# A change to a kernel

A Trainium2 kernel in raw Bass. Each change is traced through the code before it is run; then its result is given, and at the end why.

## The inputs

From the reference program:

~~~python
kernel_name = 'mk_lm_tower_d1_tok_ids2048_r4_3f160b'
~~~

The reference program's inputs, by name, type and shape:

~~~text
x: int32 [16, 512]
L0_tok_embed_weight: float32 [8000, 512]
L0_tok_lora_A: float32 [8000, 16]
L0_tok_lora_B: float32 [16, 512]
L0_attn_W: float32 [512, 512]
L0_attn_target_W: float32 [512, 512]
L0_attn_delta_W: float32 [512, 512]
L0_ffn_weight: float32 [512, 512]
~~~

## The kernel

This version passes the check below. Lines that stand in the diff are not repeated here, as marked.

~~~python
from contextlib import ExitStack
import concourse.bass as bass
from concourse import mybir
P = 128
ALU = mybir.AluOpType
ACT = mybir.ActivationFunctionType
AX = mybir.AxisListType
F32 = mybir.dt.float32
F32R = mybir.dt.float32r
BF16 = mybir.dt.bfloat16
I32 = mybir.dt.int32
LORA_SCALING = 2.0
EPS = 1e-5
FP8_MAX = 448.0
FP8_BITS = 4
FP8_SUBNORMAL_STEP = 2.0**-9
LIFT = 2.0 ** (24 - FP8_BITS)
RASTER_FLOOR = 1.5 * 2.0**23 * FP8_SUBNORMAL_STEP
def token_tower(
    nc: bass.Bass,
    x: bass.AP,
    embed: bass.AP,
    lora_a: bass.AP,
    lora_b: bass.AP,
    attn_w: bass.AP,
    attn_delta: bass.AP,
    ffn_w: bass.AP,
    out: bass.AP,
):
    V, D = embed.shape
    R = lora_a.shape[1]
    KC = D // P
    x_flat = x.rearrange("b s -> (b s)")
    TILES = x_flat.shape[0] // P
    PAIRS = TILES // 2
    assert 8 * R == P
    x_dram = x_flat.rearrange("(p i) -> p i", i=TILES)
    out_dram = out.rearrange("b s d -> (b s) d").rearrange("(p i) d -> p i d", i=TILES)
    with ExitStack() as ctx:
        def sb(name, shape, dt=F32):
            return ctx.enter_context(nc.sbuf_tensor(name, shape, dt))
        def psum(name):
            return ctx.enter_context(nc.psum_tensor(name, [P, D], F32))
        def sem(name):
            return ctx.enter_context(nc.semaphore(name))
        ident = sb("ident", [P, P])
        neg_ident_r = sb("neg_ident_r", [P, P], F32R)
        ident_b = sb("ident_b", [P, P], BF16)
        neg_ident_b = sb("neg_ident_b", [P, P], BF16)
        minus_half = sb("minus_half", [P, 1])
        ones = sb("ones", [P, 2 * 2 * R])
        ids_raw = sb("ids_raw", [P, TILES], I32)
        ids_wrap = sb("ids_wrap", [P, TILES])
        ids_sum = sb("ids_sum", [P, TILES])
        ids = sb("ids", [P, TILES], I32)
        lora_b8 = sb("lora_b8", [P, D])
        lora_bh = sb("lora_bh", [P, D], F32R)
        lora_bs = sb("lora_bs", [P, D], F32R)
        wa_in = sb("wa_in", [P, KC, D])
        wd_in = sb("wd_in", [P, KC, D])
        wa_sum = sb("wa_sum", [P, KC])
        wf_in = sb("wf_in", [P, KC, D])
        wf_max = sb("wf_max", [P, KC * KC])
        wf_scale = sb("wf_scale", [P, KC * KC])
        wf_inv = sb("wf_inv", [P, KC * KC])
        wf_v = sb("wf_v", [P, KC, D])
        wf_abs = sb("wf_abs", [P, KC, D], BF16)
        wf_raster = sb("wf_raster", [P, KC, D], BF16)
        wf_t = sb("wf_t", [P, KC, D])
        wf_q = sb("wf_q", [P, KC, D])
        wf_deq = sb("wf_deq", [P, KC, D])
        wa_hi = sb("wa_hi", [P, KC, D], F32R)
        wa_lo = sb("wa_lo", [P, KC, D], F32R)
        wf_hi = sb("wf_hi", [P, KC, D], F32R)
        wf_lo = sb("wf_lo", [P, KC, D], F32R)
        ids_base = sb("ids_base", [P, 2], I32)
        ids_lora = sb("ids_lora", [P, 2], I32)
        base = [sb(f"base{u}", [P, D]) for u in range(2)]
# ... lines 79 to 85 stand in the diff
        rstd0 = [sb(f"rstd0_{u}", [P, 1]) for u in range(2)]
        hi_t = [sb(f"hi_t{u}", [P, KC, P], F32R) for u in range(2)]
        lo_t = [sb(f"lo_t{u}", [P, KC, P], F32R) for u in range(2)]
        h1 = [sb(f"h1_{u}", [P, D]) for u in range(2)]
        sum1 = [sb(f"sum1_{u}", [P, 1]) for u in range(2)]
        cen = sb("cen", [P, D])
        ssq1 = [sb(f"ssq1_{u}", [P, 1]) for u in range(2)]
        var1 = [sb(f"var1_{u}", [P, 1]) for u in range(2)]
        rstd1 = [sb(f"rstd1_{u}", [P, 1]) for u in range(2)]
        bmax = [sb(f"bmax{u}", [P, KC]) for u in range(2)]
        binv = sb("binv", [P, KC])
        v = sb("v", [P, D])
        v_abs = sb("v_abs", [P, D], BF16)
        raster = sb("raster", [P, D], BF16)
# ... lines 100 to 106 stand in the diff
        lora_ps = psum("lora_ps")
        ht_ps = psum("ht_ps")
        y_ps = psum("y_ps")
        qt_ps = psum("qt_ps")
        ffn_ps = [psum(f"ffn_ps{b}") for b in range(KC)]
        banks = [lora_ps, ht_ps, y_ps, qt_ps, *ffn_ps]
        ids_landed, attn_landed, ffn_landed, lorab_landed = map(
            sem, ("ids_landed", "attn_landed", "ffn_landed", "lorab_landed"))
        zeroed, neg_ready, consts_ready, ids_step, ids_ready = map(
            sem, ("zeroed", "neg_ready", "consts_ready", "ids_step", "ids_ready"))
        lorab_hi, lorab_ready = map(sem, ("lorab_hi", "lorab_ready"))
        wa_step, wa_centred, wf_step, wf_abs_ready, wf_deq_ready = map(
            sem, ("wa_step", "wa_centred", "wf_step", "wf_abs_ready", "wf_deq_ready"))
        w_turned, w_hi_ready, w_lo_ready = map(sem, ("w_turned", "w_hi_ready", "w_lo_ready"))
        base_landed = [sem(f"base_landed{u}") for u in range(2)]
        a_landed = sem("a_landed")
        ids_set, ids_lora_set = sem("ids_set"), sem("ids_lora_set")
        a_hi_ready, a_split_ready = sem("a_hi_ready"), sem("a_split_ready")
        at_turned, at_ready = sem("at_turned"), sem("at_ready")
        lora_ready, h0_ready, ssq0_ready, var0_ready, rstd0_ready = map(
            sem, ("lora_ready", "h0_ready", "ssq0_ready", "var0_ready", "rstd0_ready"))
        ht_ready, hi_ready, rest_ready, lo_ready, y_ready = map(
            sem, ("ht_ready", "hi_ready", "rest_ready", "lo_ready", "y_ready"))
        h1_ready, cen_ready, ssq1_ready, var1_ready, rstd1_ready = map(
            sem, ("h1_ready", "cen_ready", "ssq1_ready", "var1_ready", "rstd1_ready"))
        bmax_ready, binv_ready, v_ready, v_abs_ready, raster_ready, bscale_ready = map(
# ... lines 133 to 161 stand in the diff
            sp.dma_start(ids_raw[:], x_dram).then_inc(ids_landed, 16)
            for g in range(P // R):
                sp.dma_start(lora_b8[g * R:(g + 1) * R, :], lora_b).then_inc(lorab_landed, 16)
            sp.dma_start(wa_in[:], attn_w.rearrange("(c p) k -> p c k", p=P)).then_inc(attn_landed, 16)
            sp.dma_start(wd_in[:], attn_delta.rearrange("(c p) k -> p c k", p=P)).then_inc(attn_landed, 16)
            sp.dma_start(wf_in[:], ffn_w.rearrange("(c p) k -> p c k", p=P)).then_inc(ffn_landed, 16)
# ... lines 168 to 176 stand in the diff
        @block.gpsimd
        def _(pool):
            n = 0
            for t, fill in ((ident, 1.0), (ident_b, 1.0), (neg_ident_b, -1.0)):
                n += 1
                pool.memset(t[:], 0.0).then_inc(zeroed, 1)
                pool.wait_ge(zeroed, n)
                if t is ident:
                    pool.affine_select(out=neg_ident_r[:], in_=ident[:], compare_op=ALU.not_equal, fill=-1.0, base=0,
                                       pattern=[[-1, P]], channel_multiplier=1).then_inc(neg_ready, 1)
                    pool.wait_ge(neg_ready, 1)
                pool.affine_select(out=t[:], in_=t[:], compare_op=ALU.not_equal, fill=fill, base=0,
                                   pattern=[[-1, P]], channel_multiplier=1).then_inc(consts_ready, 1)
            pool.memset(minus_half[:], -0.5).then_inc(consts_ready, 1)
            pool.memset(ones[:], 1.0).then_inc(consts_ready, 1)
            pool.wait_ge(consts_ready, 5)
# ... lines 193 to 243 stand in the diff
        def _(act):
            def hi_of_weight(n, hi, c):
                act.wait_ge(w_turned, n + 1)
                act.activation(hi[:, c, :], banks[n][:], ACT.Copy, scale=1.0 / D if n < KC else 1.0)\
                   .then_inc(w_hi_ready, 1)
            for c in range(KC):
                hi_of_weight(c, wa_hi, c)
# ... lines 251 to 297 stand in the diff
                    act.activation(wf_abs[:], wf_v[:], ACT.Abs, scale=LIFT).then_inc(wf_abs_ready, 1)
                    for c in range(KC):
                        hi_of_weight(KC + c, wf_hi, c)
            steps(act, step, before)
        @block.tensor
        def _(pe):
            pe.wait_ge(consts_ready, 5)
            def turn_weight(ready, w, first):
                pe.wait_ge(ready, 1)
                for c in range(KC):
                    for o in range(KC):
                        last = pe.transpose(banks[first + c][:, o * P:(o + 1) * P], w[:, o, c * P:(c + 1) * P], ident[:])
                    last.then_inc(w_turned, 1)
            turn_weight(wa_centred, wa_in, 0)
            def step(k, u):
# ... lines 313 to 339 stand in the diff
                    for c in range(KC):
                        cs = slice(c * P, (c + 1) * P)
                        pe.matmul(qt_ps[:, cs], raster[:, cs], neg_ident_b[:], start=True, stop=False)
# ... lines 343 to 365 stand in the diff
                            wait(pe, qt_ready, t + 1)
                        else:
                            wait(pe, added[b], t)
                        pe.matmul(ffn_ps[b][:], q_t[:, b, :], wf_hi[:, b, :], start=True, stop=False)
                        pe.matmul(ffn_ps[b][:], q_t[:, b, :], wf_lo[:, b, :], start=False, stop=True)\
                          .then_inc(ffn_ready[b], 1)
            def before(i):
                if i == FIRST:
                    pe.wait_ge(w_lo_ready, KC)
                    pe.wait_ge(lorab_ready, 1)
                if i == 0:
                    turn_weight(wf_deq_ready, wf_deq, KC)
                if i == 1:
                    pe.wait_ge(w_lo_ready, 2 * KC)
            steps(pe, step, before)
        @block.vector
        def _(dve):
            dve.wait_ge(ids_landed, 16)
            dve.tensor_scalar(ids_wrap[:], ids_raw[:], 0.0, float(V), ALU.is_lt, ALU.mult).then_inc(ids_step, 1)
            dve.wait_ge(ids_step, 1)
            dve.tensor_tensor(ids_sum[:], ids_raw[:], ids_wrap[:], ALU.add).then_inc(ids_step, 1)
            dve.wait_ge(ids_step, 2)
            dve.tensor_scalar(ids[:], ids_sum[:], float(V - 1), 0.0, ALU.min, ALU.max).then_inc(ids_ready, 1)
            dve.wait_ge(lorab_landed, 16 * (P // R))
            dve.tensor_scalar(lora_bh[:], lora_b8[:], LORA_SCALING, None, ALU.mult).then_inc(lorab_hi, 1)
            dve.wait_ge(lorab_hi, 1)
            for g in range(4):
                rows = slice(32 * g, 32 * (g + 1))
                if g % 2 == 0:
                    last = dve.tensor_copy(lora_bs[rows, :], lora_bh[rows, :].bitcast(F32))
                else:
                    last = dve.scalar_tensor_tensor(out=lora_bs[rows, :], in0=lora_b8[rows, :], scalar=LORA_SCALING,
                                                    in1=lora_bh[rows, :].bitcast(F32), op0=ALU.mult,
                                                    op1=ALU.subtract)
            last.then_inc(lorab_ready, 1)
            dve.wait_ge(attn_landed, 32)
            dve.tensor_tensor(wd_in[:], wa_in[:], wd_in[:], ALU.add).then_inc(wa_step, 1)
            dve.wait_ge(wa_step, 1)
            dve.tensor_reduce(wa_sum[:], wd_in[:], AX.X, ALU.add).then_inc(wa_step, 1)
            dve.wait_ge(wa_step, 2)
            for c in range(KC):
                last = dve.tensor_scalar(wa_in[:, c, :], wd_in[:, c, :], float(D), wa_sum[:, c:c + 1],
                                         ALU.mult, ALU.subtract)
            last.then_inc(wa_centred, 1)
            def lo_of_weight(n, hi, lo, c):
                dve.wait_ge(w_hi_ready, n + 1)
                dve.scalar_tensor_tensor(out=lo[:, c, :], in0=banks[n][:], scalar=1.0 / D if n < KC else 1.0,
                                         in1=hi[:, c, :].bitcast(F32), op0=ALU.mult, op1=ALU.subtract)\
                   .then_inc(w_lo_ready, 1)
            for c in range(KC):
                lo_of_weight(c, wa_hi, wa_lo, c)
            def blocks(t):
                return t.rearrange("p c (b k) -> p (c b) k", k=P)
            def ffn_weight():
                done = 0
                def then(ins):
                    nonlocal done
                    done += 1
                    ins.then_inc(wf_step, 1)
                    dve.wait_ge(wf_step, done)
                def spread(t):
                    return t[:].unsqueeze(2).to_broadcast([P, KC * KC, P])
                dve.wait_ge(ffn_landed, 16)
                then(dve.tensor_reduce(wf_max[:], blocks(wf_in[:]), AX.X, ALU.max, apply_absolute_value=True))
                dve.tensor_scalar(wf_scale[:], wf_max[:], 1.0 / FP8_MAX, None, ALU.mult)
                then(dve.reciprocal(wf_inv[:], wf_max[:]))
                then(dve.scalar_tensor_tensor(out=blocks(wf_v[:]), in0=blocks(wf_in[:]), scalar=FP8_MAX,
                                              in1=spread(wf_inv), op0=ALU.mult, op1=ALU.mult))
                dve.wait_ge(wf_abs_ready, 1)
                then(dve.tensor_scalar(wf_raster[:], wf_abs[:], RASTER_FLOOR, None, ALU.max))
                then(dve.tensor_tensor(wf_t[:], wf_raster[:], wf_v[:], ALU.subtract))
                then(dve.tensor_tensor(wf_q[:], wf_raster[:], wf_t[:], ALU.subtract))
                dve.tensor_tensor(blocks(wf_deq[:]), blocks(wf_q[:]), spread(wf_scale), ALU.mult)\
                   .then_inc(wf_deq_ready, 1)
                for c in range(KC):
                    lo_of_weight(KC + c, wf_hi, wf_lo, c)
            def before(i):
                if i == 0:
                    ffn_weight()
            def step(k, u):
                kn, un = tile(k, u, 1)
# ... lines 447 to 498 stand in the diff
                    dve.scalar_tensor_tensor(out=v[:].rearrange("p (b k) -> p b k", k=P),
                                             in0=cen[:].rearrange("p (b k) -> p b k", k=P), scalar=FP8_MAX,
# ... lines 501 to 518 stand in the diff
                    for b in range(2, KC):
                        add_block(b)
            steps(dve, step, before)
_INS = ["x", "L0_tok_embed_weight", "L0_tok_lora_A", "L0_tok_lora_B", "L0_attn_W", "L0_attn_delta_W", "L0_ffn_weight"]
_OUT = "out"
def kernel(**inputs):
    import numpy as _np
    import concourse.bacc as _bacc
    from concourse import mybir as _mybir
    from concourse.bass_utils import run_bass_kernel_spmd as _run
    nc = _bacc.Bacc("TRN2", target_bir_lowering=False, num_devices=1)
    arrays, args = {}, []
    for name in _INS:
        a = _np.ascontiguousarray(inputs[name])
        arrays[f"in_{name}_dram"] = a
        args.append(nc.dram_tensor(f"in_{name}_dram", a.shape, _mybir.dt.from_np(a.dtype), kind="ExternalInput").ap())
    shape = (*inputs["x"].shape, inputs["L0_tok_embed_weight"].shape[1])
    out = nc.dram_tensor(_OUT, shape, _mybir.dt.float32, kind="ExternalOutput").ap()
    token_tower(nc, *args, out)
    r = _run(nc, [arrays], core_ids=[0])
    return r.results[0][_OUT]
~~~

## The check

Each version is built for the chip and then run in the instruction-level simulator with its race detector on. The run must end, and the outputs must be finite and agree with the reference within bounds. A version can fail by a data race, a semaphore race, a deadlock, NaN or inf, wrong values, a read of memory that it has not written, or a refusal by the build. The simulator fills memory that was never written with NaN and refuses most reads of bytes that still belong to an earlier tile.

## Change 1, to the kernel above

~~~diff
--- before.py
+++ after.py
@@ -79,7 +79,7 @@
         a_rows = sb("a_rows", [P, 2, R])
         a_split = sb("a_split", [P, 2, 4, R], F32R)
         a_t = sb("a_t", [P, P], F32R)
-        h0 = [sb(f"h0_{u}", [P, D]) for u in range(2)]
+        h0 = [sb(f"h0_{u}", [P, D]) for u in range(4)]
         sum0 = [sb(f"sum0_{u}", [P, 1]) for u in range(2)]
         ssq0 = [sb(f"ssq0_{u}", [P, 1]) for u in range(2)]
         var0 = [sb(f"var0_{u}", [P, 1]) for u in range(2)]
@@ -100,7 +100,6 @@
         bscale = [sb(f"bscale{u}", [P, KC]) for u in range(2)]
         q_t = sb("q_t", [P, KC, P], F32R)
         part0 = sb("part0", [P, D])
-        acc0 = sb("acc0", [P, D])
         outb = [sb(f"outb{u}", [P, D]) for u in range(2)]
         junk = sb("junk", [P, D], BF16)
         junk1 = sb("junk1", [P, D], BF16)
@@ -133,29 +132,30 @@
             sem, ("bmax_ready", "binv_ready", "v_ready", "v_abs_ready", "raster_ready", "bscale_ready"))
         qt_turned, qt_ready = sem("qt_turned"), sem("qt_ready")
         ffn_ready = [sem(f"ffn_ready{b}") for b in range(KC)]
-        part0_ready, acc_ready = sem("part0_ready"), sem("acc_ready")
-        added = [acc_ready] + [sem(f"added{b}") for b in range(1, KC)]
-        out_ready = added[-1]
+        part0_ready, out_ready = sem("part0_ready"), sem("out_ready")
+        added = [None] + [sem(f"added{b}") for b in range(1, KC)]
         stored = [sem(f"stored{u}") for u in range(2)]
         def tile(k, u, d=0):
-            return k + (u + d) // 2, (u + d) % 2
+            return k + (u + d) // 4, (u + d) % 4
+        def pair(k, u):
+            return 2 * k + u // 2
         def exists(k, u):
-            return not isinstance(k, int) or 0 <= 2 * k + u < TILES
+            return not isinstance(k, int) or 0 <= 4 * k + u < TILES
         def wait(eng, s, value):
             if not isinstance(value, int) or value > 0:
                 eng.wait_ge(s, value)
-        FIRST, LAST = -4, TILES
-        LOOP = (1, PAIRS - 2)
+        FIRST, LAST = -5, TILES
+        LOOP = (1, TILES // 4 - 2)
         def steps(eng, step, before=None):
-            for i in range(FIRST, 2 * LOOP[0]):
+            for i in range(FIRST, 4 * LOOP[0]):
                 if before:
                     before(i)
-                step(i // 2, i % 2)
+                step(i // 4, i % 4)
             with eng.Fori(*LOOP) as k:
-                step(k, 0)
-                step(k, 1)
-            for i in range(2 * LOOP[1], LAST + 1):
-                step(i // 2, i % 2)
+                for u in range(4):
+                    step(k, u)
+            for i in range(4 * LOOP[1], LAST + 1):
+                step(i // 4, i % 4)
         block = ctx.enter_context(nc.Block())
         @block.sync
         def _(sp):
@@ -168,9 +168,9 @@
             def step(k, u):
                 k, u = tile(k, u, -1)
                 if exists(k, u):
-                    wait(sp, out_ready, 2 * k + u + 1)
-                    sp.dma_start(out_dram[:, bass.ds(2 * k + u, 1), :], outb[u][:].unsqueeze(1))\
-                      .then_inc(stored[u], 16)
+                    wait(sp, out_ready, 4 * k + u + 1)
+                    sp.dma_start(out_dram[:, bass.ds(4 * k + u, 1), :], outb[u % 2][:].unsqueeze(1))\
+                      .then_inc(stored[u % 2], 16)
             steps(sp, step)
             for u in range(2):
                 sp.wait_ge(stored[u], 16 * PAIRS)
@@ -193,51 +193,54 @@
             pool.wait_ge(ids_ready, 1)
             def step(k, u):
                 kn, un = tile(k, u, 1)
+                kp, up = tile(k, u, -1)
+                kg, ug = tile(k, u, 3)
+                ka, ua = tile(k, u, 5)
+                gather_pair = u % 2 == 1 and exists(ka, ua)
+                kc, uc = tile(k, u, 4)
+                split_pair = u % 2 == 0 and exists(kc, uc)
                 if exists(kn, un):
-                    wait(pool, var0_ready, 2 * kn + un + 1)
-                    wait(pool, h1_ready, 2 * kn + un - 1)
-                    pool.tensor_tensor(rstd0[un][:], var0[un][:], minus_half[:], ALU.pow).then_inc(rstd0_ready, 1)
-                kg, ug = tile(k, u, 3)
+                    wait(pool, h1_ready, 4 * kn + un - 1)
+                    wait(pool, var0_ready, 4 * kn + un + 1)
+                    pool.tensor_tensor(rstd0[un % 2][:], var0[un % 2][:], minus_half[:], ALU.pow).then_inc(rstd0_ready, 1)
                 if exists(kg, ug):
-                    pool.tensor_copy(ids_base[:, ug:ug + 1], ids[:, bass.ds(2 * kg + ug, 1)]).then_inc(ids_set, 1)
-                lora_pair = u == 0 and exists(k + 2, 0)
-                if lora_pair:
-                    pool.tensor_copy(ids_lora[:], ids[:, bass.ds(2 * k + 4, 2)]).then_inc(ids_lora_set, 1)
-                kp, up = tile(k, u, -1)
+                    pool.tensor_copy(ids_base[:, ug % 2:ug % 2 + 1], ids[:, bass.ds(4 * kg + ug, 1)]).then_inc(ids_set, 1)
+                if gather_pair:
+                    pool.tensor_copy(ids_lora[:], ids[:, bass.ds(4 * ka + ua, 2)]).then_inc(ids_lora_set, 1)
                 if exists(kg, ug):
-                    wait(pool, ids_set, 2 * kg + ug + 1)
-                if lora_pair:
-                    wait(pool, ids_lora_set, k + 3)
-                if exists(kp, up):
-                    wait(pool, bscale_ready, 2 * kp + up - 1)
-                    wait(pool, var1_ready, 2 * kp + up + 1)
-                    pool.tensor_tensor(rstd1[up][:], var1[up][:], minus_half[:], ALU.pow).then_inc(rstd1_ready, 1)
+                    wait(pool, ids_set, 4 * kg + ug + 1)
+                if gather_pair:
+                    wait(pool, ids_lora_set, pair(ka, ua) + 1)
+                if exists(kp, up):
+                    wait(pool, bscale_ready, 4 * kp + up - 1)
+                    wait(pool, var1_ready, 4 * kp + up + 1)
+                    pool.tensor_tensor(rstd1[up % 2][:], var1[up % 2][:], minus_half[:], ALU.pow).then_inc(rstd1_ready, 1)
                 if exists(kg, ug):
-                    pool.indirect_dma_start(base[ug][:], None, embed,
-                                            bass.IndirectOffsetOnAxis(ap=ids_base[:, ug:ug + 1], axis=0))\
-                        .then_inc(base_landed[ug], 16)
-                if lora_pair:
+                    pool.indirect_dma_start(base[ug % 2][:], None, embed,
+                                            bass.IndirectOffsetOnAxis(ap=ids_base[:, ug % 2:ug % 2 + 1], axis=0))\
+                        .then_inc(base_landed[ug % 2], 16)
+                if gather_pair:
                     for t in range(2):
                         pool.indirect_dma_start(a_rows[:, t, :], None, lora_a,
                                                 bass.IndirectOffsetOnAxis(ap=ids_lora[:, t:t + 1], axis=0))\
                             .then_inc(a_landed, 16)
-                if exists(kp, up):
-                    wait(pool, part0_ready, 2 * kp + up + 1)
-                    wait(pool, added[1], 2 * kp + up)
-                    pool.tensor_tensor(acc0[:], h1[up][:], part0[:], ALU.add).then_inc(added[0], 1)
-                q = k + 2
-                if u == 1 and exists(q, 0):
+                if split_pair:
+                    q = pair(kc, uc)
                     wait(pool, a_landed, 32 * q + 32)
                     wait(pool, at_turned, q)
                     rows = a_rows[:].unsqueeze(2)
                     pool.tensor_tensor(a_split[:, :, 0:1, :], rows, ones4.unsqueeze(2), ALU.mult).then_inc(a_hi_ready, 1)
                     wait(pool, a_hi_ready, q + 1)
-                    pool.tensor_tensor(a_split[:, :, 1:2, :], rows, a_split[:, :, 0:1, :].bitcast(F32),
-                                       ALU.subtract)
-                    pool.tensor_tensor(a_split[:, :, 3:4, :], rows, a_split[:, :, 0:1, :].bitcast(F32),
-                                       ALU.subtract)
+                    for c in (1, 3):
+                        pool.tensor_tensor(a_split[:, :, c:c + 1, :], rows, a_split[:, :, 0:1, :].bitcast(F32),
+                                           ALU.subtract)
                     pool.tensor_tensor(a_split[:, :, 2:3, :], rows, ones4.unsqueeze(2), ALU.mult)\
                         .then_inc(a_split_ready, 1)
+                if exists(kp, up):
+                    t = 4 * kp + up
+                    wait(pool, part0_ready, t + 1)
+                    wait(pool, added[KC - 1], t + 1)
+                    pool.tensor_tensor(outb[up % 2][:], outb[up % 2][:], part0[:], ALU.add).then_inc(out_ready, 1)
             ones4 = ones[:, 0:2 * R].rearrange("p (t r) -> p t r", t=2)
             steps(pool, step)
         @block.scalar
@@ -251,47 +254,50 @@
             def step(k, u):
                 kn, un = tile(k, u, 1)
                 kp, up = tile(k, u, -1)
+                kl, ul = tile(k, u, 2)
+                kq, uq = tile(k, u, 3)
                 if exists(kn, un):
-                    t = 2 * kn + un
+                    t = 4 * kn + un
+                    wait(act, y_ready, t - 1)
+                    wait(act, rest_ready, t + 1)
+                    act.activation(lo_t[un % 2][:].rearrange("p c t -> p (c t)"), ht_ps[:], ACT.Copy)\
+                       .then_inc(lo_ready, 1)
+                if exists(kl, ul):
+                    t = 4 * kl + ul
+                    wait(act, var0_ready, t - 1)
+                    wait(act, h0_ready, t + 1)
+                    act.activation(junk[:], h0[ul][:], ACT.Square, bias=sum0[ul % 2][:], scale=-float(D),
+                                   accum_out=ssq0[ul % 2][:]).then_inc(ssq0_ready, 1)
+                if exists(kp, up):
+                    t = 4 * kp + up
+                    wait(act, ffn_ready[KC - 1], t)
+                    wait(act, qt_turned, t + 1)
+                    act.activation(q_t[:].rearrange("p c t -> p (c t)"), qt_ps[:], ACT.Copy).then_inc(qt_ready, 1)
+                if exists(kl, ul):
+                    t = 4 * kl + ul
                     wait(act, y_ready, t - 1)
                     wait(act, ht_ready, t + 1)
-                    act.activation(hi_t[un][:].rearrange("p c t -> p (c t)"), ht_ps[:], ACT.Copy)\
+                    act.activation(hi_t[ul % 2][:].rearrange("p c t -> p (c t)"), ht_ps[:], ACT.Copy)\
                        .then_inc(hi_ready, 1)
-                if exists(kp, up):
-                    t = 2 * kp + up
+                if u % 2 == 1 and exists(kq, uq):
+                    wait(act, lora_ready, 4 * kq + uq)
+                    wait(act, at_turned, pair(kq, uq) + 1)
+                    act.activation(a_t[:], lora_ps[:, 0:P], ACT.Copy).then_inc(at_ready, 1)
+                if exists(kp, up):
+                    t = 4 * kp + up
+                    wait(act, out_ready, t)
+                    wait(act, bscale_ready, t + 1)
+                    wait(act, ffn_ready[0], t + 1)
+                    act.activation(part0[:], ffn_ps[0][:], ACT.Copy, scale=bscale[up % 2][:, 0:1])\
+                       .then_inc(part0_ready, 1)
+                if exists(k, u):
+                    t = 4 * k + u
                     wait(act, raster_ready, t)
                     wait(act, v_ready, t + 1)
                     act.activation(v_abs[:], v[:], ACT.Abs, scale=LIFT).then_inc(v_abs_ready, 1)
                     wait(act, var1_ready, t - 1)
                     wait(act, cen_ready, t + 1)
-                    act.activation(junk1[:], cen[:], ACT.Square, accum_out=ssq1[up][:]).then_inc(ssq1_ready, 1)
-                if u == 0 and exists(k + 1, 0):
-                    wait(act, lora_ready, 2 * (k + 1))
-                    wait(act, at_turned, k + 2)
-                    act.activation(a_t[:], lora_ps[:, 0:P], ACT.Copy).then_inc(at_ready, 1)
-                if exists(kn, un):
-                    t = 2 * kn + un
-                    wait(act, var0_ready, t - 1)
-                    wait(act, h0_ready, t + 1)
-                    act.activation(junk[:], h0[un][:], ACT.Square, bias=sum0[un][:], scale=-float(D),
-                                   accum_out=ssq0[un][:]).then_inc(ssq0_ready, 1)
-                if exists(kp, up):
-                    t = 2 * kp + up
-                    wait(act, ffn_ready[KC - 1], t)
-                    wait(act, qt_turned, t + 1)
-                    act.activation(q_t[:].rearrange("p c t -> p (c t)"), qt_ps[:], ACT.Copy).then_inc(qt_ready, 1)
-                if exists(kn, un):
-                    t = 2 * kn + un
-                    wait(act, rest_ready, t + 1)
-                    act.activation(lo_t[un][:].rearrange("p c t -> p (c t)"), ht_ps[:], ACT.Copy)\
-                       .then_inc(lo_ready, 1)
-                if exists(kp, up):
-                    t = 2 * kp + up
-                    wait(act, added[0], t)
-                    wait(act, bscale_ready, t + 1)
-                    wait(act, ffn_ready[0], t + 1)
-                    act.activation(part0[:], ffn_ps[0][:], ACT.Copy, scale=bscale[up][:, 0:1])\
-                       .then_inc(part0_ready, 1)
+                    act.activation(junk1[:], cen[:], ACT.Square, accum_out=ssq1[u % 2][:]).then_inc(ssq1_ready, 1)
             def before(i):
                 if i == 0:
                     act.wait_ge(wf_step, 3)
@@ -313,27 +319,27 @@
                 kn, un = tile(k, u, 1)
                 kp, up = tile(k, u, -1)
                 kl, ul = tile(k, u, 2)
+                kq, uq = tile(k, u, 3)
+                if exists(kl, ul):
+                    wait(pe, h0_ready, 4 * kl + ul)
+                    wait(pe, at_ready, pair(kl, ul) + 1)
+                    rows = slice(ul % 2 * 4 * R, (ul % 2 + 1) * 4 * R)
+                    pe.matmul(lora_ps[:], a_t[rows, :], lora_bs[rows, :], start=True, stop=True)\
+                      .then_inc(lora_ready, 1)
                 if exists(kn, un):
-                    t = 2 * kn + un
-                    wait(pe, lo_ready, t)
-                    wait(pe, h0_ready, t + 1)
+                    wait(pe, hi_ready, 4 * kn + un + 1)
+                    pe.matmul(ht_ps[:], neg_ident_r[:], hi_t[un % 2][:].rearrange("p c t -> p (c t)"),
+                              start=False, stop=True, skip_group_check=True).then_inc(rest_ready, 1)
+                if exists(k, u):
+                    wait(pe, h1_ready, 4 * k + u)
+                    wait(pe, lo_ready, 4 * k + u + 1)
                     for c in range(KC):
-                        last = pe.matmul(ht_ps[:, c * P:(c + 1) * P], h0[un][:, c * P:(c + 1) * P], ident[:],
-                                         is_transpose=True, start=(c == 0), stop=False, skip_group_check=True)
-                    last.then_inc(ht_ready, 1)
-                if u == 0 and exists(k + 1, 0):
-                    wait(pe, h0_ready, 2 * (k + 1))
-                    wait(pe, a_split_ready, k + 2)
-                    pe.transpose(lora_ps[:, 0:P], a_split[:].bitcast(F32).rearrange("p t s r -> p (t s r)"), ident[:])\
-                      .then_inc(at_turned, 1)
-                if exists(k, u):
-                    wait(pe, h1_ready, 2 * k + u)
-                    wait(pe, hi_ready, 2 * k + u + 1)
-                    for c in range(KC):
-                        pe.matmul(y_ps[:], hi_t[u][:, c, :], wa_hi[:, c, :], start=(c == 0), stop=False)
-                        pe.matmul(y_ps[:], hi_t[u][:, c, :], wa_lo[:, c, :], start=False, stop=False)
-                if exists(kp, up):
-                    t = 2 * kp + up
+                        pe.matmul(y_ps[:], hi_t[u % 2][:, c, :], wa_hi[:, c, :], start=(c == 0), stop=False)
+                        pe.matmul(y_ps[:], hi_t[u % 2][:, c, :], wa_lo[:, c, :], start=False, stop=False)
+                        last = pe.matmul(y_ps[:], lo_t[u % 2][:, c, :], wa_hi[:, c, :], start=False, stop=(c == KC - 1))
+                    last.then_inc(y_ready, 1)
+                if exists(kp, up):
+                    t = 4 * kp + up
                     wait(pe, qt_ready, t)
                     wait(pe, v_ready, t + 1)
                     wait(pe, raster_ready, t + 1)
@@ -343,23 +349,21 @@
                         pe.matmul(qt_ps[:, cs], v[:, cs], ident[:], is_transpose=True, start=False, stop=False)
                         last = pe.matmul(qt_ps[:, cs], raster[:, cs], ident_b[:], start=False, stop=True)
                     last.then_inc(qt_turned, 1)
-                if exists(kn, un):
-                    wait(pe, hi_ready, 2 * kn + un + 1)
-                    pe.matmul(ht_ps[:], neg_ident_r[:], hi_t[un][:].rearrange("p c t -> p (c t)"),
-                              start=False, stop=True, skip_group_check=True).then_inc(rest_ready, 1)
-                if exists(k, u):
-                    wait(pe, lo_ready, 2 * k + u + 1)
+                if exists(kl, ul):
+                    t = 4 * kl + ul
+                    wait(pe, lo_ready, t)
+                    wait(pe, h0_ready, t + 1)
                     for c in range(KC):
-                        last = pe.matmul(y_ps[:], lo_t[u][:, c, :], wa_hi[:, c, :], start=False, stop=(c == KC - 1))
-                    last.then_inc(y_ready, 1)
-                if exists(kl, ul):
-                    wait(pe, h0_ready, 2 * kl + ul)
-                    wait(pe, at_ready, kl + 1)
-                    rows = slice(ul * 4 * R, (ul + 1) * 4 * R)
-                    pe.matmul(lora_ps[:], a_t[rows, :], lora_bs[rows, :], start=True, stop=True)\
-                      .then_inc(lora_ready, 1)
-                if exists(kp, up):
-                    t = 2 * kp + up
+                        last = pe.matmul(ht_ps[:, c * P:(c + 1) * P], h0[ul][:, c * P:(c + 1) * P], ident[:],
+                                         is_transpose=True, start=(c == 0), stop=False, skip_group_check=True)
+                    last.then_inc(ht_ready, 1)
+                if u % 2 == 1 and exists(kq, uq):
+                    wait(pe, h0_ready, 4 * kq + uq)
+                    wait(pe, a_split_ready, pair(kq, uq) + 1)
+                    pe.transpose(lora_ps[:, 0:P], a_split[:].bitcast(F32).rearrange("p t s r -> p (t s r)"), ident[:])\
+                      .then_inc(at_turned, 1)
+                if exists(kp, up):
+                    t = 4 * kp + up
                     for b in range(KC):
                         if b == 0:
                             wait(pe, part0_ready, t)
@@ -447,52 +451,53 @@
                 kp, up = tile(k, u, -1)
                 kl, ul = tile(k, u, 2)
                 if exists(kp, up):
-                    t = 2 * kp + up
+                    t = 4 * kp + up
                     wait(dve, rstd1_ready, t - 1)
                     wait(dve, ssq1_ready, t + 1)
-                    dve.tensor_scalar(var1[up][:], ssq1[up][:], float(D) ** -3, EPS, ALU.mult, ALU.add)\
+                    dve.tensor_scalar(var1[up % 2][:], ssq1[up % 2][:], float(D) ** -3, EPS, ALU.mult, ALU.add)\
                        .then_inc(var1_ready, 1)
                 if exists(kn, un):
-                    t = 2 * kn + un
+                    t = 4 * kn + un
                     wait(dve, rstd0_ready, t - 1)
                     wait(dve, ssq0_ready, t + 1)
-                    dve.tensor_scalar(var0[un][:], ssq0[un][:], float(D) ** -3, EPS, ALU.mult, ALU.add)\
+                    dve.tensor_scalar(var0[un % 2][:], ssq0[un % 2][:], float(D) ** -3, EPS, ALU.mult, ALU.add)\
                        .then_inc(var0_ready, 1)
+                if exists(kl, ul):
+                    t = 4 * kl + ul
+                    wait(dve, ht_ready, t - 3)
+                    wait(dve, h1_ready, t - 3)
+                    wait(dve, base_landed[ul % 2], 16 * (pair(kl, ul) + 1))
+                    wait(dve, lora_ready, t + 1)
+                    dve.scalar_tensor_tensor(out=h0[ul][:], in0=lora_ps[:], scalar=1.0, in1=base[ul % 2][:],
+                                             op0=ALU.mult, op1=ALU.add, accum_out=sum0[ul % 2][:]).then_inc(h0_ready, 1)
                 if exists(k, u):
-                    t = 2 * k + u
-                    wait(dve, added[0], t - 1)
+                    t = 4 * k + u
+                    wait(dve, added[1], t - 1)
                     wait(dve, cen_ready, t - 1)
                     wait(dve, rstd0_ready, t + 1)
                     wait(dve, y_ready, t + 1)
-                    dve.scalar_tensor_tensor(out=h1[u][:], in0=y_ps[:], scalar=rstd0[u][:], in1=h0[u][:],
-                                             op0=ALU.mult, op1=ALU.add, accum_out=sum1[u][:]).then_inc(h1_ready, 1)
-                if exists(kl, ul):
-                    t = 2 * kl + ul
-                    wait(dve, ht_ready, t - 1)
-                    wait(dve, h1_ready, t - 1)
-                    wait(dve, base_landed[ul], 16 * (kl + 1))
-                    wait(dve, lora_ready, t + 1)
-                    dve.scalar_tensor_tensor(out=h0[ul][:], in0=lora_ps[:], scalar=1.0, in1=base[ul][:],
-                                             op0=ALU.mult, op1=ALU.add, accum_out=sum0[ul][:]).then_inc(h0_ready, 1)
-                if exists(kp, up):
-                    t = 2 * kp + up
+                    dve.scalar_tensor_tensor(out=h1[u % 2][:], in0=y_ps[:], scalar=rstd0[u % 2][:], in1=h0[u][:],
+                                             op0=ALU.mult, op1=ALU.add, accum_out=sum1[u % 2][:]).then_inc(h1_ready, 1)
+                if exists(kp, up):
+                    t = 4 * kp + up
                     wait(dve, added[KC - 1], t - 1)
+                    wait(dve, part0_ready, t - 1)
                     wait(dve, rstd1_ready, t + 1)
-                    dve.tensor_scalar(bscale[up][:], bmax[up][:], rstd1[up][:], 1.0 / (FP8_MAX * D),
+                    dve.tensor_scalar(bscale[up % 2][:], bmax[up % 2][:], rstd1[up % 2][:], 1.0 / (FP8_MAX * D),
                                       ALU.mult, ALU.mult).then_inc(bscale_ready, 1)
                 if exists(k, u):
-                    t = 2 * k + u
+                    t = 4 * k + u
                     wait(dve, ssq1_ready, t)
                     wait(dve, v_ready, t)
                     wait(dve, h1_ready, t + 1)
-                    dve.tensor_scalar(cen[:], h1[u][:], float(D), sum1[u][:], ALU.mult, ALU.subtract)\
+                    dve.tensor_scalar(cen[:], h1[u % 2][:], float(D), sum1[u % 2][:], ALU.mult, ALU.subtract)\
                        .then_inc(cen_ready, 1)
                     wait(dve, bscale_ready, t - 1)
                     wait(dve, cen_ready, t + 1)
-                    dve.tensor_reduce(bmax[u][:], cen[:].rearrange("p (b k) -> p b k", k=P), AX.X, ALU.max,
+                    dve.tensor_reduce(bmax[u % 2][:], cen[:].rearrange("p (b k) -> p b k", k=P), AX.X, ALU.max,
                                       apply_absolute_value=True).then_inc(bmax_ready, 1)
                     wait(dve, bmax_ready, t + 1)
-                    dve.reciprocal(binv[:], bmax[u][:]).then_inc(binv_ready, 1)
+                    dve.reciprocal(binv[:], bmax[u % 2][:]).then_inc(binv_ready, 1)
                     wait(dve, qt_turned, t)
                     wait(dve, v_abs_ready, t)
                     wait(dve, binv_ready, t + 1)
@@ -501,18 +506,20 @@
                                              in1=binv[:].unsqueeze(2).to_broadcast([P, KC, P]),
                                              op0=ALU.mult, op1=ALU.mult).then_inc(v_ready, 1)
                 def add_block(b):
-                    t = 2 * kp + up
+                    t = 4 * kp + up
                     if b == 1:
-                        wait(dve, stored[up], 16 * kp)
-                    wait(dve, added[b - 1], t + 1)
+                        wait(dve, bscale_ready, t + 1)
+                        wait(dve, stored[up % 2], 16 * pair(kp, up))
+                    else:
+                        wait(dve, added[b - 1], t + 1)
                     wait(dve, ffn_ready[b], t + 1)
-                    dve.scalar_tensor_tensor(out=outb[up][:], in0=ffn_ps[b][:], scalar=bscale[up][:, b:b + 1],
-                                             in1=acc0[:] if b == 1 else outb[up][:], op0=ALU.mult, op1=ALU.add)\
+                    dve.scalar_tensor_tensor(out=outb[up % 2][:], in0=ffn_ps[b][:], scalar=bscale[up % 2][:, b:b + 1],
+                                             in1=h1[up % 2][:] if b == 1 else outb[up % 2][:], op0=ALU.mult, op1=ALU.add)\
                        .then_inc(added[b], 1)
                 if exists(kp, up):
                     add_block(1)
                 if exists(k, u):
-                    t = 2 * k + u
+                    t = 4 * k + u
                     wait(dve, v_abs_ready, t + 1)
                     dve.tensor_scalar(raster[:], v_abs[:], RASTER_FLOOR, None, ALU.max).then_inc(raster_ready, 1)
                 if exists(kp, up):
~~~

### Trace

1. Hunks in order.
   - `h0` grows from 2 to 4 buffers and `acc0` goes.
   - `acc_ready` goes, and `out_ready` becomes a semaphore of its own. `added[0]` becomes `None`.
   - `tile`, `exists` and `steps` count in fours. `pair` is new, and `FIRST` becomes -5.
   - SP stores use `outb[u % 2]` and `stored[u % 2]`.
   - Pool: the row gather is at i+5 on odd steps, the split at i+4 on even steps, and the final add into `outb` is for i-1.
   - ACT, PE and DVE bodies are reordered. The `h0`, ht and hi work moves to i+2, and the at transpose to i+3.
   - `add_block(1)` reads `h1` in place of `acc0`.

2. Loop ranges. 2048 ids give TILES = 16 and PAIRS = 8, so `LOOP` = (1, 2). The steps are i = -5..3, one trip for 4..7, then 8..16. In the trip `exists` is always true: i+5 is at most 12 and i-1 is at least 3, so no missing tile is touched. `tile(k,0,-1)` gives (k-1, 3), and -5 gives (-2, 3), whose +5 is tile 0. With R = 16 from the assert and D = 512 as the 2 KiB banks suggest, KC = 4.

3. Lora path, first pairs.
   - Pair 0 is gathered at -5, split at -4, and turned on PE at -3 with `a_t`. `lora` of tile 0 follows at -2.
   - Pair 1 goes at -3, -2, -1, and the last pair (tile 14) at 9, 10, 11.
   - Can the gather at -3 overwrite `ids_lora` while pair 0's DMA reads it? The split at -4 stood on `wait(pool, a_landed, 32 * q + 32)`, so that DMA has landed.
   - `a_rows` is read by the split's tensor ops. The next gather follows `wait(pool, ids_lora_set, pair(ka, ua) + 1)`, raised by a copy queued behind them on Pool, whose queue is strict FIFO. The Trainium skill's GPSIMD page warns that the cores are not a barrier to each other, but completion of the later copy needs all eight cores, and each core takes its own share in order.
   - `a_split` is rewritten after `at_turned` reaches q.

4. `lora_ps`. The transpose for tile i+3 waits `h0_ready` i+3, so h0(i+2) has read the bank. `a_t` waits `lora_ready` i+3, so both users of the old `a_t` are done. The next `lora` waits `at_ready` at pair+1, hence after ACT's read, and `h0_ready` t. Each bank crossing is ordered.

5. `base`. Pool at step i gathers tile i+3 into the slot of i+1. Could h0(i+1) still be reading? Pool has waited `var0_ready` i+2; var0(i+1) waited `ssq0_ready`, which waited `h0_ready` i+2. At -3 and -2 there is no predecessor; at -1 the wait on var0(0) covers tile 2. The `ids_base` column is covered by the same chain. The landing count 16*(t//2+1) matches, with one DMA outstanding per semaphore.

6. `h0` with four slots: tile i+2 replaces i-2. Readers are ht (`ht_ready` t-3 = i-1, so tile i-2 is done), h1 (`h1_ready` t-3), and ACT's Square, which DVE met through `ssq0_ready` when making var0(i-2). `sum0` has two slots: its old reader ssq0(i) was met at step i-1. h1(i) reads `h0[u]`, matching the `h0[ul]` written two steps earlier.

7. `ht_ps` now spans a step boundary. Transposes of i+2 wait `lo_ready` i+2, so lo(i+1) is over. hi(i+2) waits `ht_ready`; rest waits `hi_ready` in the following step; lo waits `rest_ready`. No other matmul opens a group in this bank in between, so the accumulation state stays as the transposes left it. `hi_t[i%2]` is rewritten after `y_ready` i+1, and rest(i) lies ahead of y(i) on PE.

8. y group: start is on the first c, stop on the last `lo_t` matmul. PE waits `h1_ready` i before overwriting `y_ps`, and `lo_ready` i+1; `hi_ready` was met at rest. The sum holds the same terms in another order.

9. Output chain.
   - The removed `wait(dve, added[0], t - 1)` guarded Pool's read of `h1`. Pool no longer reads it; `added[1]` t-1 guards `add_block(1)` of i-2.
   - `add_block(1)` takes PSUM in0 and SBUF in1, which is legal. It waits the new `bscale_ready` t+1 and `stored` 16*(t//2), so store(t-2) has finished.
   - Pool's final add waits `part0_ready` t+1 and `added[KC - 1]` t+1, with SBUF operands only. ACT rewrites `part0` after `out_ready` t; SP stores after `out_ready` t+1.
   - `bscale` has gained `part0_ready` t-1 beside `added[KC - 1]`, covering ACT's read.
   - The value is h1 + blocks 1..3 + block 0, the same sum.

10. Is there a cycle in step i? DVE starts on ssq1(i-1) and ssq0(i+1), both from ACT's previous step. h0(i+2) needs lora(i+2), first on PE. PE's y needs lo(i), from ACT's previous step. DVE's v(i) needs qt(i-1), which needs raster(i-1). bscale(i-1) needs Pool's rstd1(i-1), ahead of Pool's final add. PE ffn(i-1) needs q_t(i-1), part0(i-2) and added(i-2). ACT part0(i-1) needs out(i-2), from Pool's previous step. raster(i) waits v_abs(i), which follows part0(i-1); the latter needs bscale(i-1) and ffn bank 0, neither of which needs raster(i). All edges point back.

11. `before`: at i = 0 DVE, ACT and PE meet for the ffn weights. Steps up to -1 need only Pool, PE, ACT and DVE work of steps up to -1: h0(1), ht(1), lo(0), at of pair 1, var0(0). PE's ffn(0) is at step 1, after `w_lo_ready` 2*KC. No cycle appears.

12. Remaining buffers. `rstd0` slots wait `h1_ready` i, `rstd1` waits `bscale_ready` i-2, `bmax` waits `bscale_ready` t-1, and `v_abs` waits `raster_ready` t. In the final steps each `stored` reaches 16*8. Space grows by 4 KiB less 2 KiB, with the named tensors near 143 KiB. Lines 343 to 365 stand partly out of view; what shows of the ffn waits uses `added[b]` only for b of at least 1.

13. Forecast. No unordered access, cycle or wrong index was found. The riskiest new access is Pool's in-place add on `outb`, closed by `wait(pool, added[KC - 1], t + 1)` before it and by `stored` behind `out_ready` after it. The version should pass.

Verdict before the run: it passes the check (chance of passing: 86 in 100).

### Result

The version passed the check.

## Why change 1 passed

A near version failed with a data race:

~~~text
RaceCondition: Single-core race (core 0)
READ(bscale1) without proper synchronization with prior op WRITE(bscale1) which is DVE instruction #859, but this READ is only synchronized with DVE instructions through #858.
Prior Instruction I-2742 : DVE TensorScalarPtr wait:S[rstd1_ready]>=64 out=[dt.float32@bscale1_set:[[4, 128], [1, 4]]] in=[dt.float32@bmax1_set:[[4, 128], [1, 4]], dt.float32@rstd1_1_set:[[1, 128], [1, 1]], 0.000004359654017857143] op0=AluOpType.mult reverse0=False op1=AluOpType.mult reverse1=False apply_transpose=False is_tensor_scalar_addr=False is_scalar_tensor_tensor=False is_tensor_tensor_scan=False negate_second_output=False  update:S[bscale_ready]++1
[cut]
~~~

From that version to this one:

~~~diff
--- before.py
+++ after.py
@@ -451,5 +451,4 @@
                 kp, up = tile(k, u, -1)
                 kl, ul = tile(k, u, 2)
-                kq, uq = tile(k, u, 3)
                 if exists(kp, up):
                     t = 4 * kp + up
@@ -510,4 +509,5 @@
                     t = 4 * kp + up
                     if b == 1:
+                        wait(dve, bscale_ready, t + 1)
                         wait(dve, stored[up % 2], 16 * pair(kp, up))
                     else:
~~~

The place most easily broken is the bscale read in `add_block(1)`. DVE writes `bscale[up % 2]` and reads it back in the same step. Before change 1, `wait(dve, added[b - 1], t + 1)` ordered this for b == 1: Pool's `acc0` add followed `part0_ready`, and ACT wrote `part0` only after `wait(act, bscale_ready, t + 1)`. Change 1 removes that chain; `ffn_ready[1]` does not depend on bscale.

The passing version adds `wait(dve, bscale_ready, t + 1)`. The near version lacks it, and its message names the pair's write: DVE #859, writing `bscale1`, with the read synchronized only through #858. The other differing line, the unused `kq, uq`, is inert.

Its `rstd1_ready>=64` gives t = 63. Likely this is the last step, where `exists(k, u)` is false. In earlier steps `wait(dve, cen_ready, t + 1)` meets a DVE instruction issued after the bscale write, so it likely orders that write too; the message shows no earlier step.

The rule is in the message and in the Trainium skill's VectorE page: the DRAIN does not make a same-engine read-after-write safe, and a per-partition scalar operand can be read stale. The chip was not run.

The trace in hindsight. Step 9 decided it by quoting the new `bscale_ready` t+1, but it did not say that this replaces the lost `acc0` chain.

Step 1, "The `h0`, ht and hi work moves to i+2": DVE already wrote `h0` for i+2 before the change; ht, hi and ACT's `ssq0` Square are what moved there.

Step 2, "TILES = 16 and PAIRS = 8": the message's t = 63 needs at least 64 tiles and 32 pairs, so "LOOP = (1, 2)" ends at 14 or more, and the step numbers "4..7, then 8..16" and "at most 12" fall with it. Step 3, "tile 14": the last pair starts at tile 62 or later. Step 12, "each `stored` reaches 16*8": at least 16*32; "near 143 KiB": the printed tensors sum to about 146 with 64 tiles. Step 13 names Pool's `outb` add as riskiest; the near version failed on bscale.

Step 12, "stand partly out of view": the hunk `@@ -343,23 +349,21 @@` prints lines 343 to 365 whole. Its ffn waits are `part0_ready` t and `qt_ready` t+1 for bank 0, and `added[b]` t for the others. The pass settles the cycle question for the simulator.

To carry over. When a change to a DVE chain drops a wait on another engine, check whether that wait also ordered a DVE write before a later DVE read, and test the last step, where skipped blocks take their waits with them.
